# A change to a kernel

A Trainium2 kernel in raw Bass. Each change is traced through the code before it is run; then its result is given, and at the end why.

## The inputs

From the reference program:

~~~python
kernel_name = 'mk_flamingo_gated_d1_seqx_r4_0e9701'
~~~

The reference program's inputs, by name, type and shape:

~~~text
x: float32 [8, 256, 256]
ctx_1024: float32 [8, 256, 256]
mask_BxSxS2_ik1: int32 [8, 256, 256]
g_xattn: float32 [1]
g_ffn: float32 [1]
L0_xattn_Wq: float32 [256, 256]
L0_xattn_bq: float32 [256]
L0_xattn_Wk: float32 [256, 256]
L0_xattn_bk: float32 [256]
L0_xattn_Wv: float32 [256, 256]
L0_xattn_bv: float32 [256]
L0_xattn_ln_gamma: float32 [256]
L0_xattn_ln_beta: float32 [256]
L0_ffn_wqkv: float32 [2, 256, 1536]
L0_ffn_q_scale: float32 [2, 64]
L0_ffn_k_scale: float32 [2, 64]
L0_ffn_wo: float32 [2, 512, 256]
L0_ffn_ln_g: float32 [2, 256]
L0_ffn_ln_b: float32 [2, 256]
L0_ffn_w1: float32 [2, 256, 1364]
L0_ffn_b1: float32 [2, 1364]
L0_ffn_w2: float32 [2, 682, 256]
L0_ffn_b2: float32 [2, 256]
~~~

## The kernel

This version passes the check below. Parts that the changes do not touch are left out, as marked.

~~~python
from contextlib import ExitStack
import concourse.bass as bass
from concourse import mybir
P = 128
F32 = mybir.dt.float32
F32R = mybir.dt.float32r
I32 = mybir.dt.int32
ALU = mybir.AluOpType
ACT = mybir.ActivationFunctionType
AX = mybir.AxisListType
NEG = -1.0e30
LN_EPS = 1e-5
# ... lines 13 to 16 left out
def wait(eng, semaphore, value):
    if isinstance(value, int) and value <= 0:
        return
    eng.wait_ge(semaphore, value)
def wait_apart(eng, passed, *waits):
    for semaphore, value in waits:
        wait(eng, semaphore, value)
    eng.sem_inc(passed, 1)
def build(nc, x, ctx_in, mask, g_xattn, g_ffn, Wq, bq, Wk, bk, Wv, bv, ln_gamma, ln_beta,
          wqkv, q_scale, k_scale, wo, ln_g, ln_b, w1, b1, w2, b2, rot_tab, win_mask, ident_in, shift_in, out):
    NB, S, D = x.shape
    T = S // P
    KC = D // P
# ... lines 30 to 37 left out
    GT = P // 2
    W1C = 2 * HF + GT + HT
    STEPS = DEPTH * NB
    XSCALE = float(D) ** -0.5
    YTC = S + 3
    NS, SB = 4, 3
    assert S == 2 * P and D == 2 * P and DEPTH == 2
    xmid = nc.dram_tensor("xmid", [NB, P, T * D], F32, kind="Internal").ap()
    ystream = nc.dram_tensor("ystream", [STEPS, P, T * D], F32, kind="Internal").ap()
    st = ExitStack()
    with st:
        def sb(name, shape, dt=F32):
            return st.enter_context(nc.sbuf_tensor(name, shape, dt))
        def sem(name):
            return st.enter_context(nc.semaphore(name))
        wqkv_hl = [sb(f"wqkv_{n}", [P, KC, 3 * INNER], F32R) for n in ("hi", "lo")]
        wo_hl = [sb(f"wo_{n}", [P, PAIRS, D], F32R) for n in ("hi", "lo")]
        w1_hl = [sb(f"w1_{n}", [P, KC, W1C], F32R) for n in ("hi", "lo")]
        w2_hl = [sb(f"w2_{n}", [P, HC, D], F32R) for n in ("hi", "lo")]
# ... lines 57 to 64 left out
        bv_bc = sb("bv_bc", [P, D])
        gam_bc = sb("gam_bc", [P, D])
        bet_bc = sb("bet_bc", [P, D])
        b2_bc = [sb(f"b2_bc{l}", [P, D]) for l in range(DEPTH)]
# ... lines 69 to 73 left out
        XTILES = 17
        arena = sb("arena", [P, XTILES + 3, T * D])
        x_in, c_in, m_raw, x_res, xn, xnT, cT, xqT, xkT, xv, mbias, xs, xp, xpT, xc, x_mid, y_new = (
            arena[:, i, :].rearrange("p (t d) -> p t d", t=T) for i in range(XTILES))
        m_in = m_raw.bitcast(I32)
        wq_sb, wk_sb, wv_sb = (arena[:, XTILES + i, :].rearrange("p (k d) -> p k d", k=KC) for i in range(3))
        x1b, yo, xm_res = (arena[:, XTILES + i, :].rearrange("p (t d) -> p t d", t=T) for i in range(3))
        raw = arena[:, 0:XTILES, :].rearrange("p i n -> p (i n)")
        cols = [0]
        for c in (KC * 3 * INNER, PAIRS * D, KC * W1C, HC * D):
            cols.append(cols[-1] + c)
        assert cols[-1] <= XTILES * T * D
        wqkv_raw, wo_raw, w1_raw, w2_raw = (
            raw[:, cols[i]:cols[i + 1]].rearrange("p (k n) -> p k n", k=k)
            for i, k in enumerate((KC, PAIRS, KC, HC)))
# ... lines 89 to 95 stand in the diff
        turned = sb("turned", [P, 3 * 2 * INNER])
        t1 = turned[:, 0:T * 2 * INNER].rearrange("p (t n) -> p t n", t=T)
        t2 = turned[:, T * 2 * INNER:3 * 2 * INNER]
        sqb = sb("sqb", [P, 2 * INNER])
# ... lines 100 to 109 left out
        x1 = sb("x1", [P, T, D])
# ... lines 111 to 115 left out
        hn = sb("hn", [P, T, D])
# ... lines 117 to 122 left out
        assert W1C <= 3 * T * D and HC * D <= 4 * 3 * P
# ... lines 124 to 126 left out
        def halves(i):
            return ps[:, i, :].rearrange("p (t n) -> p t n", t=2)
        ident_loaded, wx_in, cst_in, rot_in, cst2_in, wa_in, wb_in, wc_in = (
            sem(n) for n in ("ident_loaded", "wx_in", "cst_in", "rot_in", "cst2_in", "wa_in", "wb_in", "wc_in"))
# ... lines 131 to 136 stand in the diff
        touch_set, q1_done, u_last = sem("touch_set"), sem("q1_done"), sem("u_last")
        dve_passed, pool_passed = sem("dve_passed"), sem("pool_passed")
        x_loaded, c_loaded, m_loaded, xres_loaded = (
            sem(n) for n in ("x_loaded", "c_loaded", "m_loaded", "xres_loaded"))
        xmid_stored, y_stored = sem("xmid_stored"), sem("y_stored")
        stats, var, eps_add, rstd_done = (
            [sem(f"{n}_{k}") for k in ("x", "ctx", "mid")] for n in ("stats", "var", "eps", "rstd"))
        (xn_done, c_tr, xn_tr, cT_done, xnT_done, k_mm, q_mm, v_mm, kT_x, qT_x,
         v_x, s_mm, mb_done, smax, nbx, exp_x, rlx, p_tr, pT_x, ctx_mm, xc_done, tn_done, tg_done,
         xmid_done, xrb_done, y_done_x) = (sem(n) for n in (
             "xn_done", "c_tr", "xn_tr", "cT_done", "xnT_done", "k_mm", "q_mm",
             "v_mm", "kT_x", "qT_x", "v_x", "s_mm", "mb_done", "smax", "nbx", "exp_x", "rlx", "p_tr",
             "pT_x", "ctx_mm", "xc_done", "tn_done", "tg_done", "xmid_done", "xrb_done", "y_done_x"))
        ynext_in, yres_in, xm_in, res_stored = (
            sem(n) for n in ("ynext_in", "yres_in", "xm_in", "res_stored"))
        (y_tr, sh_mm, yT_high, yT_done, qk_mm, v_mm2, sq_done, ss_done, ssc_done, rn_done, rot_done, sum_done, ksum_done,
         ks_done, v_done, o_high, hT_high, u_raw, u_high, qk_tr, q_done, k_done, s_mm2, mn_done, e_done, rl_done,
         pn_done, pt_tr, pT_done, pv_mm, o_done, wo_mm, x1_done, hbn_a, hbn, heps, hrstd, hneg_done, hshift_done, hn_done, h_tr,
         hT_done, up_mm, gl_done, u_done, xb_done, dn_mm, yo_done, res_done) = (sem(n) for n in (
# ... lines 156 to 162 left out
        def rows(ap):
            return ap.rearrange("(t p) d -> p t d", p=P)
# ... lines 165 to 173 left out
        def raws(l):
            if l == 0:
                return [turned[:].rearrange("p (k n) -> p k n", k=KC), kT[:],
                        arena[:, 0:8, :].rearrange("p (k i) n -> p k (i n)", k=KC)[:, :, 0:W1C],
                        pT[:].rearrange("p a n -> p (a n)")[:, 0:HC * D].rearrange("p (k n) -> p k n", k=HC)]
            return [wqkv_raw, wo_raw, w1_raw, w2_raw]
        def pieces(l, part):
# ... lines 181 to 187 left out
            if part == "wb":
# ... lines 189 to 202 left out
        def _(sp):
            def load_x(b):
                sp.dma_start(x_in, rows(x[b])).then_inc(x_loaded, 16)
            def load_c(b):
                sp.dma_start(c_in, rows(ctx_in[b])).then_inc(c_loaded, 16)
            def load_m(b):
                sp.dma_start(m_in, rows(mask[b])).then_inc(m_loaded, 16)
            sp.dma_start(ident[:], ident_in).then_inc(ident_loaded, 16)
            load_c(0)
            load_x(0)
            for w, dst in ((Wk, wk_sb), (Wv, wv_sb), (Wq, wq_sb)):
                sp.dma_start(dst, w.rearrange("(k p) n -> p k n", p=P)).then_inc(wx_in, 16)
            load_m(0)
            small = [(bqk[:, 0, :], bq.rearrange("(m p) -> p m", p=P)),
# ... lines 217 to 219 left out
                     (bet_bc[:], ln_beta.partition_broadcast(P)),
# ... lines 221 to 227 left out
            for l in range(DEPTH):
# ... lines 229 to 231 left out
                for half in range(2):
                    o = half * HID
                    q = half * GT
                    small += [(b1_sb[:, l, half, 0:HC - 1],
                               b1[l, o:o + HID - HT].rearrange("(c p) -> p c", p=P)),
                              (b1_sb[q:q + HT, l, half, HC - 1:HC],
                               b1[l, o + HID - HT:o + HID].unsqueeze(1))]
            assert 16 * len(small[12:]) == CONSTS
            for dst, src in small[:7]:
                sp.dma_start(dst, src, allow_slow_non_contiguous=True).then_inc(cst_in, 16)
            def load_layer(l, part):
                wqkv_to, wo_to, w1_to, w2_to = raws(l)
                if part == 0:
                    sp.dma_start(wqkv_to, wqkv[l].rearrange("(k p) n -> p k n", p=P)).then_inc(wa_in, 16)
                elif part == 1:
                    sp.dma_start(wo_to, wo[l].rearrange("(k p) n -> p k n", p=P)).then_inc(wa_in, 16)
                elif part == 2:
                    w1_of = w1[l].rearrange("(k p) n -> p k n", p=P)
                    for to, of, n in ((0, 0, HF), (HF, HID, HF), (2 * HF, HF, GT), (2 * HF + GT, HID + HF, HT)):
                        sp.dma_start(w1_to[:, :, to:to + n], w1_of[:, :, of:of + n]).then_inc(wb_in, 16)
                else:
                    sp.dma_start(w2_to[:, 0:HC - 1, :],
                                 w2[l, 0:HID - HT, :].rearrange("(c p) n -> p c n", p=P)).then_inc(wc_in, 16)
                    sp.dma_start(w2_to[0:HT, HC - 1, :], w2[l, HID - HT:HID, :]).then_inc(wc_in, 16)
            def load_constants(which):
# ... lines 257 to 281 stand in the diff
                    load_layer(0, 1)
                    for dst, src in small[7:12]:
# ... lines 284 to 305 stand in the diff
                if la is not None:
                    wait(sp, x1_done, s)
                    sp.dma_start(flat(y_res), ystream[s]).then_inc(yres_in, 16)
                    if not (isinstance(s, int) and s == STEPS - 1):
                        wait(sp, y_tr, s + 1)
                        if la == 0:
# ... lines 312 to 314 left out
                        sp.dma_start(flat(y_next), ystream[s + 1]).then_inc(ynext_in, 16)
                if lf == 1:
                    sp.wait_ge(res_done, f)
                    sp.dma_start(arena[:, XTILES + 2, :], xmid[f - NB]).then_inc(xm_in, 16)
                if lf is not None:
                    sp.wait_ge(res_done, s)
                    sp.dma_start(rows(out[f - NB]) if lf else ystream[f + NB].rearrange("p (t d) -> p t d", t=T),
# ... lines 322 to 325 left out
        def _(pe):
            mm = nc.tensor.matmul
            def transpose_rows(src, b):
                for k in range(KC):
                    for t in range(T):
                        last = nc.tensor.transpose(bank(b)[:, k * S + t * P:k * S + t * P + P],
                                                   src[:, t, k * P:(k + 1) * P], ident[:])
# ... lines 333 to 338 left out
            def project_T(w, src, b, done):
                for m in range(KC):
                    for k in range(KC):
                        last = mm(bank(b)[:, m * S:(m + 1) * S], w[:, k, m * P:(m + 1) * P],
                                  src[:, k, :], start=(k == 0), stop=(k == KC - 1))
                last.then_inc(done, 1)
# ... lines 345 to 361 left out
            def weigh_values(b):
# ... lines 363 to 365 left out
                for qt in range(T):
                    for kt in range(T):
                        last = mm(bank(7)[:, qt * D:(qt + 1) * D], xpT[:, kt, qt * P:(qt + 1) * P],
                                  xv[:, kt, :], start=(kt == 0), stop=(kt == T - 1))
                last.then_inc(ctx_mm, 1)
            def turn(b, project, weigh, finish, ahead):
                if not project:
                    return
                if project:
# ... lines 375 to 377 left out
                    pe.wait_ge(xn_done, T * (b + 1))
                    wait(pe, xnT_done, b)
                    transpose_rows(xn, 1).then_inc(xn_tr, 1)
                if weigh:
                    score(b - 1)
                if project:
                    if isinstance(b, int) and b == 0:
# ... lines 385 to 387 left out
                    project_T(wk_sb, cT, 2, k_mm)
                    wait(pe, v_x, b)
                    for t in range(T):
                        for k in range(KC):
                            last = mm(bank(4)[:, t * D:(t + 1) * D], cT[:, k, t * P:(t + 1) * P],
                                      wv_sb[:, k, :], start=(k == 0), stop=(k == KC - 1))
                    last.then_inc(v_mm, 1)
                if weigh:
                    transpose_probs(b - 1)
                if project:
                    pe.wait_ge(xnT_done, b + 1)
                    wait(pe, qT_x, KC * b)
                    project_T(wq_sb, xnT, 3, q_mm)
# ... lines 401 to 426 left out
            def step(s, la, lf):
                f = s - 1
                def project(t, parts):
                    i = 0 if t == 0 else 3
                    if t == 0 and 0 in parts:
                        pe.wait_ge(yT_done, s + 1)
                        if isinstance(s, int) and s == 0:
# ... lines 434 to 439 left out
                    for j in parts:
# ... lines 441 to 445 left out
                        if t == 0 and isinstance(s, int) and s in (0, NB):
                            pe.wait_ge(wa_low, FIRST * la + j + 1)
# ... lines 448 to 454 left out
                def up(c):
                    i = 5 + c % 2
                    if c == 0:
                        pe.wait_ge(hT_done, s)
                        if lf == 1 or (isinstance(s, int) and s == 1):
# ... lines 460 to 462 left out
                    if c < 2:
                        pe.wait_ge(o_done, PAIRS * s)
                        if c == 1 and la is not None:
# ... lines 466 to 520 left out
                def down(n):
# ... lines 522 to 524 left out
                    o = bank(7)[:, t * D:(t + 1) * D]
# ... lines 526 to 533 left out
                def shift_rows():
# ... lines 535 to 537 left out
                    mm(o[:, 0, :], shift[:, 0:P], x1[:, 0, P:D], start=True, stop=True)
                    mm(o[:, 1, :], shift[:, 0:P], x1[:, 1, P:D], start=True, stop=False)
                    mm(o[:, 1, :], shift[:, P:2 * P], x1[:, 0, P:D], start=False, stop=True).then_inc(sh_mm, 1)
                A, F = la is not None, lf is not None
                first = isinstance(s, int) and s == 0
# ... lines 543 to 587 left out
                if A:
# ... lines 589 to 596 left out
                    for h in range(HEADS + 1):
# ... lines 598 to 604 left out
                        if isinstance(s, int) and s == 1 and h == HEADS - 1:
# ... lines 606 to 610 left out
                    if not (isinstance(s, int) and s == STEPS - 1):
# ... lines 612 to 616 left out
                if A:
                    pe.wait_ge(mn_done, T * HEADS * (s + 1))
                    if isinstance(s, int) and s in (0, NB):
                        pe.wait_ge(wa_low, FIRST * (la + 1))
                    if isinstance(s, int) and s == 1:
                        pe.wait_ge(b1_done, 6)
                    for t in range(T):
                        for c in range(PAIRS):
                            if t == 0:
                                pe.wait_ge(o_done, PAIRS * s + c + 1)
                            last = split_product(bank(2)[:, t * D:(t + 1) * D],
# ... lines 628 to 632 left out
        def _(act):
            A = nc.scalar.activation
            def high_part(l, part, i):
                loaded, made = {"wa": (wa_in, wa_high), "wb": (wb_in, wb_high), "wc": (wc_in, wc_high)}[part]
                act.wait_ge(loaded, 16 * {"wa": 2, "wb": WB_PARTS, "wc": 2}[part] * (l + 1))
                if l and part == "wa":
                    act.wait_ge(wo_mm, NB)
                if l and part == "wc":
                    act.wait_ge(dn_mm, NB)
                if part == "wb":
                    act.wait_ge(w1_scaled, KC * l + i + 1)
                    if l:
                        act.wait_ge(up_mm, HC * NB)
                full, high, low = pieces(l, part)[i]
                A(high, full, ACT.Copy).then_inc(made, 1)
                if part == "wc" and i == 1:
                    A(w2_hl[0][GT:GT + HT, HC - 1, :], full, ACT.Copy).then_inc(w2_copied, 1)
            def turn(b, project, weigh, finish, ahead):
                def projected(i):
                    mm_done, done, dst, j = ((k_mm, kT_x, xkT, 1), (q_mm, qT_x, xqT, 0))[i]
                    act.wait_ge(mm_done, b + 1)
                    wait(act, s_mm, b)
                    if isinstance(b, int) and b == 0:
                        act.wait_ge(cst_in, 16 * 7)
                    for m in range(KC):
                        A(dst[:, m, :], halves(2 + i)[:, m, :], ACT.Identity,
                          bias=bqk[:, j, m:m + 1]).then_inc(done, 1)
                if project:
                    act.wait_ge(c_tr, b + 1)
                    wait(act, v_mm, b)
                    A(cT, halves(0), ACT.Copy).then_inc(cT_done, 1)
# ... lines 664 to 669 stand in the diff
                    wait(act, p_tr, b - 1)
                    for t in range(T):
                        A(xp[:, t, :], xs[:, t, :], ACT.Exp, bias=xnb[:, t:t + 1], scale=XSCALE,
# ... lines 673 to 678 stand in the diff
                    A(xpT, halves(6), ACT.Copy).then_inc(pT_x, 1)
                if 2 <= b < 2 + FIRST:
                    high_part(0, "wa", b - 2)
                elif b == 6:
                    high_part(0, "wc", 0)
# ... lines 684 to 697 stand in the diff
                A(dst, halves(0), ACT.Copy).then_inc(yT_high, 1)
            def between(b):
                if b == 1:
                    A(tg[:], g_in[:], ACT.Tanh).then_inc(tanh_done, 1)
                    act.wait_ge(touch_set, 1)
# ... lines 703 to 708 stand in the diff
                f = s - 1
                def squares(t, j):
                    act.wait_ge(qk_mm, 2 * (T * s + t) + j + 1)
                    wait(act, ss_done, 2 * (T * s + t) + j - 1)
# ... lines 713 to 718 left out
                def gelu(c):
# ... lines 720 to 722 left out
                    if c < HC - 1:
                        A(gl[:, c % 2, :], ps[:, 5 + c % 2, S:2 * S], ACT.Gelu,
                          bias=b1_sb[:, lf, 1, c:c + 1]).then_inc(gl_done, 1)
                    else:
                        A(gl[0:r, c % 2, :], ps[GT:GT + r, 5 + c % 2, 0:S], ACT.Gelu,
                          bias=b1_sb[GT:GT + r, lf, 1, c:c + 1]).then_inc(gl_done, 1)
# ... lines 729 to 741 left out
                def exps(h):
# ... lines 743 to 746 left out
                    for t, (a, b) in enumerate(((0, P), (P, 3 * P))):
                        A(pr[:, h % NS, a:b], sm[:, h % NS, a:b], ACT.Exp, bias=mn[:, h, t:t + 1],
                          scale=-1.0, accum_out=ls[:, h, t:t + 1]).then_inc(e_done, 1)
# ... lines 750 to 757 left out
                if isinstance(s, int) and s == NB:
                    for i in range(FIRST):
                        high_part(1, "wa", i)
                def normalise_rows():
# ... lines 762 to 765 left out
                    for t in range(T):
                        for i, half in enumerate((x1[:, t, 0:P], bank(7)[:, t * P:(t + 1) * P])):
                            last = A(hn[:, t, i * P:(i + 1) * P], half, ACT.Identity,
                                     bias=hmr[:, t:t + 1], scale=hrs[:, t:t + 1])
                    last.then_inc(hn_done, 1)
                if la is not None:
# ... lines 772 to 776 left out
                if la is not None:
# ... lines 778 to 784 left out
                if la is not None:
# ... lines 786 to 790 left out
                if la is not None:
# ... lines 792 to 794 left out
                if la is not None:
# ... lines 796 to 801 left out
                    high_u(3)
                if la is not None:
                    keys_T(1)
# ... lines 805 to 810 stand in the diff
                    exps(1)
                    for h in range(HEADS):
                        if h + 2 < HEADS:
                            exps(h + 2)
# ... lines 815 to 822 stand in the diff
                if isinstance(s, int) and s == NB:
                    high_part(1, "wc", 0)
                    high_part(1, "wc", 1)
            run_steps(act, step)
        @block.vector
        def _(dve):
            V = nc.vector
            V.memset(nhalf[:], -0.5).then_inc(nhalf_set, 1)
            V.memset(table_touch[:], 0.0).then_inc(touch_set, 1)
            def statistics(kind, n, values):
                for t in range(T):
                    V.bn_stats(xst[:, kind, t, :], values[:, t, :]).then_inc(stats[kind], 1)
# ... lines 835 to 845 stand in the diff
                dve.wait_ge(var[1], T * (b + 1))
                for t in range(T):
                    V.scalar_tensor_tensor(xc[:, t, :], halves(7)[:, t, :], xmv[:, 1, t, 0:1], gam_bc[:],
                                           ALU.subtract, ALU.mult).then_inc(xc_done, 1)
            def add_context(b):
                dve.wait_ge(xc_done, T * (b + 1))
# ... lines 852 to 876 stand in the diff
                                    ALU.add).then_inc(v_x, 1)
                if weigh:
                    wait_apart(dve, dve_passed, (s_mm, b), (mb_done, b),
                               (exp_x, T * (b - 1)))
                    for t in range(T):
                        V.tensor_tensor_reduce(xs[:, t, :], halves(5)[:, t, :], mbias[:, t, :], 1.0, NEG,
                                               ALU.add, ALU.max, xmx[:, t:t + 1]).then_inc(smax, 1)
                    dve.wait_ge(smax, T * b)
                    V.tensor_scalar(xnb[:], xmx[:], -XSCALE, None, ALU.mult).then_inc(nbx, 1)
                if project:
                    dve.wait_ge(m_loaded, 16 * (b + 1))
                    wait(dve, smax, T * b)
                    V.tensor_scalar(mbias, m_in, 0, NEG, ALU.is_equal, ALU.mult).then_inc(mb_done, 1)
# ... lines 890 to 898 stand in the diff
                dve.wait_ge(made, n * l + i + 1)
                V.tensor_tensor(low, full, high.bitcast(F32), ALU.subtract).then_inc(ready, 1)
            def fold_offset(l):
                dve.wait_ge(b1_mm, l + 1)
                sums = ps[:, b1_bank[l], 0:2 * HC].rearrange("p (h c) -> p h c", h=2)
                V.tensor_tensor(b1_sb[:, l, :, 0:HC - 1], b1_sb[:, l, :, 0:HC - 1], sums[:, :, 0:HC - 1],
                                ALU.add).then_inc(b1_done, 1)
                for half, q in enumerate((0, GT)):
                    b = b1_sb[q:q + HT, l, half, HC - 1:HC]
                    V.tensor_tensor(b, b, sums[q:q + HT, 0, HC - 1:HC], ALU.add).then_inc(b1_done, 1)
            def low_yT(n):
                dve.wait_ge(yT_high, n)
                hi, lo = (p[:].rearrange("p (k c) -> p k c", c=YTC)[:, :, 0:S] for p in yT)
                V.tensor_tensor(lo, halves(0), hi.bitcast(F32), ALU.subtract).then_inc(yT_done, 1)
            def between(b):
                if b == 2:
                    dve.wait_ge(tanh_done, 1)
                    V.tensor_scalar(gam_bc[:], gam_bc[:], tg[:, 0:1], None, ALU.mult).then_inc(prep_done, 1)
                    V.tensor_scalar(bet_bc[:], bet_bc[:], tg[:, 0:1], None, ALU.mult).then_inc(prep_done, 1)
# ... lines 918 to 926 left out
            def step(s, la, lf):
                f = s - 1
                def norms(t, j):
                    dve.wait_ge(sq_done, 2 * (T * s + t) + j + 1)
                    wait(dve, rn_done, T * (s - 1) + t + 1 if not isinstance(s, int) or s else 0)
                    V.tensor_reduce(ss[:, t, j * HEADS:(j + 1) * HEADS],
                                    sqb[:, j * INNER:(j + 1) * INNER].rearrange("p (h d) -> p h d", d=DH),
                                    AX.X, ALU.add).then_inc(ss_done, 1)
# ... lines 935 to 938 left out
                def rotate_cos(t):
                    wait(dve, qk_tr, 2 * (T * (s - 1) + t + 1) if not isinstance(s, int) or s else 0)
                    qk, a1, _ = turned_parts(t)
                    tc = tc_sb[la][:, t].unsqueeze(2).to_broadcast([P, 2, HEADS, DH])
                    V.tensor_tensor(a1, qk, tc, ALU.mult)
                def rotate_sin(t):
# ... lines 945 to 947 left out
                    ts = ts_sb[la][:, t].unsqueeze(2).to_broadcast([P, 2, HEADS, DH])
                    V.tensor_tensor(a2[:, :, :, 0:H], qk[:, :, :, H:DH], ts[:, :, :, 0:H], ALU.mult)
                    V.tensor_tensor(a2[:, :, :, H:DH], qk[:, :, :, 0:H], ts[:, :, :, H:DH], ALU.mult)\
                        .then_inc(rot_done, 1)
                def add_queries(t):
                    dve.wait_ge(rot_done, T * s + t + 1)
                    V.tensor_tensor(t1[:, t, 0:INNER], t1[:, t, 0:INNER], t2[:, 0:INNER],
                                    ALU.add).then_inc(sum_done, 1)
                def add_both(t):
                    dve.wait_ge(rot_done, T * s + t + 1)
                    V.tensor_tensor(t1[:, t, :], t1[:, t, :], t2, ALU.add).then_inc(sum_done, 1)
                def scale_heads(t):
# ... lines 960 to 964 left out
                    by = rn[:, t, :].unsqueeze(2).to_broadcast([P, 2 * HEADS, DH])
                    V.tensor_tensor(heads, heads, by, ALU.mult).then_inc(ks_done, 1)
                def low_hT():
                    dve.wait_ge(hT_high, s)
                    V.tensor_tensor(hT[1][:], halves(7), hT[0][:].bitcast(F32), ALU.subtract).then_inc(hT_done, 1)
                def gated(c):
# ... lines 971 to 975 left out
                    V.scalar_tensor_tensor(u_full[c % 4][0:r, :], ps[0:r, 5 + c % 2, 0:S],
                                           b1_sb[0:r, lf, 0, c:c + 1], gl[0:r, c % 2, :],
                                           ALU.add, ALU.mult).then_inc(u_raw, 1)
                def high_last_u():
                    c, r = HC - 1, hrows[HC - 1]
                    dve.wait_ge(u_raw, HC * s)
                    V.tensor_copy(u[0][0:r, c, :], u_full[c % 4][0:r, :]).then_inc(u_last, 1)
                def low_oT(pair):
                    dve.wait_ge(o_high, PAIRS * s + pair + 1)
                    V.tensor_tensor(oT[1][:, pair, :], bank(5 + pair % 2)[:, 0:S],
                                    oT[0][:, pair, :].bitcast(F32), ALU.subtract).then_inc(o_done, 1)
                def row_min(h):
                    wait_apart(dve, dve_passed, (s_mm2, HEADS * s + h + 1),
                               (e_done, T * (HEADS * s + max(0, h - NS + 1))))
                    for t, (a, b) in enumerate(((0, P), (P, 3 * P))):
                        V.tensor_tensor_reduce(sm[:, h % NS, a:b], bank(h % SB)[:, a:b], wmask[:, a:b], 1.0,
                                               -NEG, ALU.add, ALU.min, mn[:, h, t:t + 1]).then_inc(mn_done, 1)
                def row_sum(h):
                    dve.wait_ge(e_done, T * (HEADS * s + h + 1))
                    wait(dve, pn_done, T * HEADS * s)
                    V.reciprocal(rl[:, h, :], ls[:, h, :]).then_inc(rl_done, 1)
                A, F = la is not None, lf is not None
                def shifted_halves(t):
                    return (x1[:, t, 0:P], bank(7)[:, t * P:(t + 1) * P])
                def row_statistics():
                    dve.wait_ge(sh_mm, s)
                    for t in range(T):
                        for i, half in enumerate(shifted_halves(t)):
                            V.bn_stats(hst[:, t, i, :], half).then_inc(hbn_a, 1)
                    wait(dve, heps, f)
                    wait(dve, hneg_done, f)
                    for t in range(T):
                        wait_apart(dve, dve_passed, (hbn_a, 2 * (T * f + t + 1)))
                        V.bn_aggr(hmv[:, t, :], hst[:, t, :, :]).then_inc(hbn, 1)
                def queries_T():
                    dve.wait_ge(qk_tr, 2 * (T * s + 1) + 1)
                    wait(dve, s_mm2, HEADS * s)
                    V.tensor_copy(qT[:, :, P:S], bank(3).rearrange("p (c n) -> p c n", c=PAIRS)).then_inc(q1_done, 1)
                def add_down():
# ... lines 1015 to 1017 left out
                    V.tensor_tensor(yo, halves(7), x1b, ALU.add).then_inc(yo_done if lf else res_done, 1)
                    if lf == 1:
                        dve.wait_ge(yo_done, s - NB)
                        dve.wait_ge(xm_in, 16 * (s - NB))
                        V.scalar_tensor_tensor(yo, yo, tg[:, 1:2], xm_res,
                                               ALU.mult, ALU.add).then_inc(res_done, 1)
                start = isinstance(s, int) and s == 0
                if isinstance(s, int) and s == NB:
# ... lines 1026 to 1052 left out
                    add_both(1)
                if F:
                    gated(2)
                if A:
# ... lines 1057 to 1066 stand in the diff
                    queries_T()
                if F:
                    gated(5)
                    high_last_u()
                if start:
                    dve.wait_ge(cst2_in, CONSTS)
                    fold_offset(0)
                if A:
                    row_min(0)
# ... lines 1076 to 1083 stand in the diff
                        if h + 3 < HEADS:
                            row_min(h + 3)
                        if h >= 4 and h % 2 == 0:
                            low_oT((h - 4) // 2)
# ... lines 1088 to 1093 stand in the diff
                    if isinstance(s, int) and s == 1:
                        fold_offset(1)
# ... lines 1096 to 1101 stand in the diff
                    wait(dve, hn_done, s)
                    wait(dve, xb_done, s)
                    V.tensor_tensor(x1[:], halves(2), y_res[:], ALU.add).then_inc(x1_done, 1)
            run_steps(dve, step)
        @block.gpsimd
        def _(pool):
            G = nc.gpsimd
            pool.wait_ge(nhalf_set, 1)
            def rstd(var, dst, a, b, after_a):
                G.tensor_scalar(dst, var, LN_EPS, 1.0, ALU.add, ALU.mult).then_inc(a, 1)
                pool.wait_ge(a, after_a)
                G.tensor_tensor(dst, dst, nhalf[:, 0:T], ALU.pow).then_inc(b, 1)
            def rstd_x(kind, n):
                wait_apart(pool, pool_passed, (var[kind], T * (n + 1)))
                rstd(xmv[:, kind, :, 1], xrs[:, kind, :], eps_add[kind], rstd_done[kind], n + 1)
            def input_rstd(n):
                wait_apart(pool, pool_passed, (xn_done, T * n))
                rstd_x(0, n)
                G.tensor_scalar(xmr[:], xmv[:, 0, :, 0], -1.0, 1.0, ALU.mult, ALU.mult).then_inc(x_neg, 1)
                pool.wait_ge(rstd_done[0], n + 1)
                pool.wait_ge(x_neg, n + 1)
                G.tensor_tensor(xmr[:], xmr[:], xrs[:, 0, :], ALU.mult).then_inc(x_shift, 1)
            def square_sums(b):
                wait_apart(pool, pool_passed, (exp_x, T * (b + 1)))
                G.tensor_tensor(xl2[:], xl[:], xl[:], ALU.mult).then_inc(rlx, 1)
                pool.wait_ge(rlx, b + 1)
                G.tensor_scalar(xl2[:], xl2[:], LN_EPS, 1.0, ALU.mult, ALU.mult).then_inc(xle_done, 1)
            def low_part(l, part, i):
                made, ready, n = {"wa": (wa_high, wa_low, FIRST), "wc": (wc_high, wc_low, 2)}[part]
# ... lines 1131 to 1151 stand in the diff
                    turning_tables(1)
# ... lines 1153 to 1159 stand in the diff
                    low_part(0, "wc", 0)
                    low_part(0, "wc", 1)
            def turning_tables(l):
                pool.wait_ge(rot_in, 16 * 5)
                H = DH // 2
                sc = qks[:, l, :].rearrange("p (a d) -> p a d", a=2).unsqueeze(1).to_broadcast([P, T, 2, DH])
                cos, sin = (rtab[:, :, i, :].rearrange("p t (a d) -> p t a d", a=2) for i in range(2))
                G.tensor_tensor(tc_sb[l][:], cos, sc, ALU.mult).then_inc(prep_done, 1)
                G.tensor_tensor(ts_sb[l][:, :, :, 0:H], sin[:, :, :, 0:H], sc[:, :, :, H:DH],
                                ALU.mult).then_inc(prep_done, 1)
                G.tensor_tensor(ts_sb[l][:, :, :, H:DH], sin[:, :, :, H:DH], sc[:, :, :, 0:H],
                                ALU.mult).then_inc(prep_done, 1)
            def between(b):
                if b == 2:
                    for part in (*yT, *u):
                        G.memset(part[:].bitcast(F32), 0.0).then_inc(zeros_set, 1)
                    for part in w2_hl:
                        G.memset(part[:, HC - 1, :].bitcast(F32), 0.0).then_inc(zeros_set, 1)
# ... lines 1178 to 1180 left out
            def step(s, la, lf):
                f = s - 1
                def inverse_norms(t):
                    wait_apart(pool, pool_passed, (ss_done, 2 * (T * s + t + 1)))
                    G.tensor_scalar(ss[:, t, :], ss[:, t, :], L2_EPS2, 1.0, ALU.max, ALU.mult)\
# ... lines 1186 to 1188 left out
                    G.tensor_tensor(rn[:, t, :], ss[:, t, :], nhalf[:], ALU.pow).then_inc(rn_done, 1)
                def add_keys(t):
                    pool.wait_ge(rot_done, T * s + t + 1)
                    G.tensor_tensor(t1[:, t, INNER:2 * INNER], t1[:, t, INNER:2 * INNER], t2[:, INNER:2 * INNER],
                                    ALU.add).then_inc(ksum_done, 1)
                def low_u(c):
                    if c < HC - 1:
                        pool.wait_ge(u_high, (HC - 1) * f + c + 1)
                    else:
                        wait_apart(pool, pool_passed, (u_done, HC * f + HC - 1))
# ... lines 1199 to 1201 left out
                    G.tensor_tensor(low, u_full[c % 4][0:r, :], u[0][0:r, c, :].bitcast(F32),
                                    ALU.subtract).then_inc(u_done, 1)
                def scale_w1(l):
                    wait_apart(pool, pool_passed, (b1_mm, l + 1))
                    w1_in = raws(l)[2]
                    for k in range(KC):
                        G.tensor_scalar(w1_in[:, k, :], w1_in[:, k, :], lgb[:, l, 0, k:k + 1], 1.0,
                                        ALU.mult, ALU.mult).then_inc(w1_scaled, 1)
                def normalise(h):
                    wait_apart(pool, pool_passed, (rl_done, HEADS * s + h + 1))
                    for t, (a, b) in enumerate(((0, P), (P, 3 * P))):
                        G.tensor_scalar(pr[:, h % NS, a:b], pr[:, h % NS, a:b], rl[:, h, t:t + 1], 1.0,
                                        ALU.mult, ALU.mult).then_inc(pn_done, 1)
                if lf is not None:
                    wait_apart(pool, pool_passed, (hbn, T * s),
                                                (hn_done, f))
                    rstd(hmv[:, :, 1], hrs[:], heps, hrstd, s)
                    G.tensor_scalar(hmr[:], hmv[:, :, 0], -1.0, 1.0, ALU.mult, ALU.mult).then_inc(hneg_done, 1)
                    pool.wait_ge(hrstd, s)
                    pool.wait_ge(hneg_done, s)
                    G.tensor_tensor(hmr[:], hmr[:], hrs[:], ALU.mult).then_inc(hshift_done, 1)
                start = isinstance(s, int) and s == 0
                if la is not None:
                    inverse_norms(0)
                    add_keys(0)
# ... lines 1227 to 1234 stand in the diff
                    G.tensor_tensor(x1b, x1[:], b2_bc[lf][:].unsqueeze(1).to_broadcast([P, T, D]),
                                    ALU.add).then_inc(xb_done, 1)
                if lf is not None:
                    for c in range(HC):
                        low_u(c)
                    wait_apart(pool, pool_passed, (u_done, HC * s))
                if la is not None:
                    for h in range(HEADS):
# ... lines 1243 to 1248 stand in the diff
                    low_part(1, "wc", 0)
                    low_part(1, "wc", 1)
            run_steps(pool, step)
CONSTS = 16 * 16
# ... lines 1253 to 1279 left out
def kernel(**inputs):
# ... lines 1281 to 1285 left out
    arrays.update(rot_tab=tab, win_mask=win, identity=eye, row_shift=down)
    nc = bacc.Bacc("TRN2", target_bir_lowering=False, num_devices=1, dynamic_dma_scratch_size=8192)
    args = [nc.dram_tensor(n, a.shape, mybir.dt.from_np(a.dtype), kind="ExternalInput").ap()
            for n, a in arrays.items()]
    out = nc.dram_tensor("out", arrays['x'].shape, F32, kind="ExternalOutput").ap()
# ... lines 1291 to 1293 left out
~~~

## The check

Each version is built for the chip and then run in the instruction-level simulator with its race detector on. The run must end, and the outputs must be finite and agree with the reference within bounds. A version can fail by a data race, a semaphore race, a deadlock, NaN or inf, wrong values, a read of memory that it has not written, or a refusal by the build. The simulator fills memory that was never written with NaN and refuses most reads of bytes that still belong to an earlier tile.

## Change 1, to the kernel above

~~~diff
--- before.py
+++ after.py
@@ -89,7 +89,7 @@
         xst = sb("xst", [P, 3, T, 6])
         xmv = sb("xmv", [P, 3, T, 2])
         xrs = sb("xrs", [P, 3, T])
-        xmx, xnb, xl, xl2, xmr = (sb(n, [P, T]) for n in ("xmx", "xnb", "xl", "xl2", "xmr"))
+        xmx, xnb, xl, xl2, xmr, mid_mr = (sb(n, [P, T]) for n in ("xmx", "xnb", "xl", "xl2", "xmr", "mid_mr"))
         y_next = sb("y_next", [P, T, D])
         y_res = sb("y_res", [P, T, D])
         yT = [sb(f"yT_{n}", [P, KC * YTC], F32R) for n in ("hi", "lo")]
@@ -131,6 +131,7 @@
         wa_high, wb_high, wc_high = sem("wa_high"), sem("wb_high"), sem("wc_high")
         wa_low, wb_low, wc_low = sem("wa_low"), sem("wb_low"), sem("wc_low")
         x_neg, x_shift, xle_done = sem("x_neg"), sem("x_shift"), sem("xle_done")
+        mid_neg, mid_shift = sem("mid_neg"), sem("mid_shift")
         w2_copied = sem("w2_copied")
         b1_mm, b1_done, w1_scaled = sem("b1_mm"), sem("b1_done"), sem("w1_scaled")
         zeros_set, nhalf_set, tanh_done, prep_done = sem("zeros_set"), sem("nhalf_set"), sem("tanh_done"), sem("prep_done")
@@ -257,25 +258,29 @@
                 for dst, src in which:
                     sp.dma_start(dst, src, allow_slow_non_contiguous=True).then_inc(cst2_in, 16)
             def turn(b, project, weigh, finish, ahead):
-                if ahead:
-                    sp.wait_ge(xn_done, T * (b + 1))
-                    load_x(b + 1)
-                if b == NB - 1:
-                    first_input()
-                if finish:
-                    wait(sp, xmid_done, b - 2)
-                    sp.dma_start(x_res, rows(x[b - 2])).then_inc(xres_loaded, 16)
+                if b == NB:
+                    for semaphore, count in ((xn_tr, NB), (q_mm, NB), (k_mm, NB), (v_mm, NB), (mb_done, NB)):
+                        sp.wait_ge(semaphore, count)
+                    load_layer(0, 2)
                 if ahead:
                     sp.wait_ge(c_tr, b + 1)
                     load_c(b + 1)
                 if finish:
-                    sp.wait_ge(xmid_done, b - 1)
-                    sp.dma_start(xmid[b - 2], arena[:, 15, :]).then_inc(xmid_stored, 16)
-                    sp.wait_ge(y_done_x, T * (b - 1))
-                    sp.dma_start(ystream[b - 2], arena[:, 16, :]).then_inc(y_stored, 16)
+                    wait(sp, xmid_done, b - 2)
+                    sp.dma_start(x_res, rows(x[b - 2])).then_inc(xres_loaded, 16)
+                if b >= 3:
+                    sp.wait_ge(y_done_x, T * (b - 2))
+                    store_y(b - 3)
                 if ahead:
                     sp.wait_ge(mb_done, b + 1)
                     load_m(b + 1)
+                if b + 2 < NB:
+                    sp.wait_ge(xn_done, T * (b + 2))
+                    load_x(b + 2)
+                if b == NB - 1:
+                    first_input()
+                if 2 <= b <= NB:
+                    store_mid(b - 2)
                 if b == 0:
                     load_layer(0, 0)
                 if b == 1:
@@ -284,22 +289,29 @@
                         sp.dma_start(dst, src, allow_slow_non_contiguous=True).then_inc(rot_in, 16)
                 if b == 2:
                     load_layer(0, 3)
-                if b == NB:
-                    for semaphore, count in ((xn_tr, NB), (q_mm, NB), (k_mm, NB), (v_mm, NB), (mb_done, NB)):
-                        sp.wait_ge(semaphore, count)
-                    load_layer(0, 2)
                 if 3 <= b < 7:
                     n = 4 * (b - 3)
                     load_constants(small[12:][n:n + 4])
+            def store_y(n):
+                sp.dma_start(ystream[n], arena[:, 16, :]).then_inc(y_stored, 16)
+            def store_mid(n):
+                sp.wait_ge(xmid_done, n + 1)
+                sp.dma_start(xmid[n], arena[:, 15, :]).then_inc(xmid_stored, 16)
             def first_input():
                 sp.wait_ge(y_stored, 16)
                 sp.dma_start(flat(y_next), ystream[0]).then_inc(ynext_in, 16)
+            sp.wait_ge(xn_done, T)
+            load_x(1)
             run_x(sp, turn)
-            sp.wait_ge(y_stored, 16 * NB)
-            sp.wait_ge(xmid_stored, 16 * NB)
+            sp.wait_ge(y_stored, 16 * (NB - 1))
             def step(s, la, lf):
                 f = s - 1
                 if isinstance(s, int) and s == 1:
+                    store_mid(NB - 1)
+                    sp.wait_ge(y_done_x, T * NB)
+                    store_y(NB - 1)
+                    sp.wait_ge(xmid_stored, 16 * NB)
+                    sp.wait_ge(y_stored, 16 * NB)
                     sp.wait_ge(wb_low, KC)
                     for part in (2, 0, 1, 3):
                         load_layer(1, part)
@@ -664,6 +676,8 @@
                     act.wait_ge(xn_tr, b + 1)
                     wait(act, q_mm, b)
                     A(xnT, halves(1), ACT.Copy).then_inc(xnT_done, 1)
+                if b >= 3:
+                    normalise_mid(b - 3)
                 if weigh:
                     act.wait_ge(nbx, b)
                     wait(act, rlx, b - 1)
@@ -673,6 +687,8 @@
                           accum_out=xl[:, t:t + 1]).then_inc(exp_x, 1)
                 if project:
                     projected(0)
+                if ahead:
+                    normalise_input(b + 1)
                 if weigh:
                     act.wait_ge(p_tr, b)
                     wait(act, ctx_mm, b - 1)
@@ -684,14 +700,18 @@
                     high_part(0, "wc", 1)
                 if project:
                     projected(1)
-                if ahead:
-                    normalise_input(b + 1)
             def normalise_input(n):
                 act.wait_ge(x_shift, n + 1)
                 wait(act, xn_tr, n)
                 for t in range(T):
                     A(xn[:, t, :], x_in[:, t, :], ACT.Identity, bias=xmr[:, t:t + 1],
                       scale=xrs[:, 0, t:t + 1]).then_inc(xn_done, 1)
+            def normalise_mid(n):
+                act.wait_ge(mid_shift, n + 1)
+                wait(act, y_stored, 16 * n)
+                for t in range(T):
+                    A(y_new[:, t, :], x_mid[:, t, :], ACT.Identity, bias=mid_mr[:, t:t + 1],
+                      scale=xrs[:, 2, t:t + 1]).then_inc(y_done_x, 1)
             def evac_yT(n):
                 act.wait_ge(y_tr, n)
                 dst = yT[0][:].rearrange("p (k c) -> p k c", c=YTC)[:, :, 0:S]
@@ -703,6 +723,8 @@
                 if b == NB:
                     act.wait_ge(zeros_set, ZEROS)
                     evac_yT(1)
+                if b == NB + 1:
+                    normalise_mid(NB - 2)
             normalise_input(0)
             run_x(act, turn, between)
             def step(s, la, lf):
@@ -805,6 +827,9 @@
                 if lf is not None:
                     high_u(4)
                     gelu(5)
+                if isinstance(s, int) and s == 0:
+                    high_part(0, "wb", 0)
+                    high_part(0, "wb", 1)
                 if la is not None:
                     A(table_touch[:, 1:2], table_touch[:, 0:1], ACT.Exp)
                     exps(0)
@@ -815,8 +840,8 @@
                         probs_T(h)
                         if h >= 3 and h % 2:
                             heads_out((h - 3) // 2)
-                        if isinstance(s, int) and s in (0, NB) and h in (3, 5):
-                            high_part(la, "wb", (h - 3) // 2)
+                        if isinstance(s, int) and s == NB and h in (3, 5):
+                            high_part(1, "wb", (h - 3) // 2)
                     if not (isinstance(s, int) and s == STEPS - 1):
                         evac_yT(s + 2)
                     heads_out(PAIRS - 1)
@@ -835,11 +860,6 @@
                 for t in range(T):
                     wait_apart(dve, dve_passed, (stats[kind], T * n + t + 1))
                     V.bn_aggr(xmv[:, kind, t, :], xst[:, kind, t, :]).then_inc(var[kind], 1)
-            def normalised(kind, n, dst, src, done):
-                dve.wait_ge(rstd_done[kind], n + 1)
-                for t in range(T):
-                    V.tensor_scalar(dst[:, t, :], src[:, t, :], xmv[:, kind, t, 0:1], xrs[:, kind, t:t + 1],
-                                    ALU.subtract, ALU.mult).then_inc(done, 1)
             def context(b):
                 dve.wait_ge(ctx_mm, b + 1)
                 statistics(1, b, halves(7))
@@ -852,25 +872,22 @@
                 dve.wait_ge(rstd_done[1], b + 1)
                 dve.wait_ge(xrb_done, b + 1)
                 wait(dve, xmid_stored, 16 * b)
+                wait(dve, y_done_x, T * b)
                 for t in range(T):
                     last = V.scalar_tensor_tensor(x_mid[:, t, :], xc[:, t, :], xrs[:, 1, t:t + 1],
                                                   x_res[:, t, :], ALU.mult, ALU.add)
                 last.then_inc(xmid_done, 1)
             def mid_statistics(b):
                 dve.wait_ge(xmid_done, b + 1)
+                wait(dve, mid_neg, b)
                 statistics(2, b, x_mid)
             def input_statistics(n):
                 dve.wait_ge(x_loaded, 16 * (n + 1))
                 wait(dve, x_neg, n)
                 statistics(0, n, x_in)
-            def normalise_mid(b):
-                wait(dve, y_stored, 16 * b)
-                normalised(2, b, y_new, x_mid, y_done_x)
             def turn(b, project, weigh, finish, ahead):
                 if not weigh and finish:
                     return
-                if finish:
-                    context(b - 2)
                 if weigh:
                     dve.wait_ge(v_mm, b)
                     V.tensor_tensor(xv, halves(4), bv_bc[:].unsqueeze(1).to_broadcast([P, T, D]),
@@ -890,9 +907,9 @@
                 if ahead:
                     input_statistics(b + 1)
                 if finish:
+                    context(b - 2)
                     add_context(b - 2)
                     mid_statistics(b - 2)
-                    normalise_mid(b - 2)
             def low_part(l, part, i):
                 made, ready, n = {"wa": (wa_high, wa_low, FIRST), "wb": (wb_high, wb_low, KC)}[part]
                 full, high, low = pieces(l, part)[i]
@@ -1057,10 +1074,6 @@
                     scale_heads(1)
                 if F:
                     gated(3)
-                if start:
-                    context(NB - 1)
-                    add_context(NB - 1)
-                    mid_statistics(NB - 1)
                 if F:
                     gated(4)
                 if A:
@@ -1076,8 +1089,6 @@
                     row_min(1)
                     row_sum(0)
                     row_min(2)
-                    if start:
-                        normalise_mid(NB - 1)
                     for h in range(HEADS):
                         if h + 1 < HEADS:
                             row_sum(h + 1)
@@ -1088,6 +1099,8 @@
                             if isinstance(s, int) and s in (0, NB):
                                 low_part(la, "wb", (h - 4) // 2)
                     low_oT(PAIRS - 2)
+                    if start:
+                        context(NB - 1)
                 if F:
                     add_down()
                 if A:
@@ -1096,6 +1109,9 @@
                     low_oT(PAIRS - 1)
                     if not (isinstance(s, int) and s == STEPS - 1):
                         low_yT(s + 2)
+                    if start:
+                        add_context(NB - 1)
+                        mid_statistics(NB - 1)
                 if A:
                     dve.wait_ge(wo_mm, s + 1)
                     dve.wait_ge(yres_in, 16 * (s + 1))
@@ -1131,21 +1147,30 @@
                 full, high, low = pieces(l, part)[i]
                 pool.wait_ge(made, n * l + i + 1)
                 G.tensor_tensor(low, full, high.bitcast(F32), ALU.subtract).then_inc(ready, 1)
+            def mid_rstd(n):
+                wait_apart(pool, pool_passed, (y_done_x, T * n))
+                rstd_x(2, n)
+                G.tensor_scalar(mid_mr[:], xmv[:, 2, :, 0], -1.0, 1.0, ALU.mult, ALU.mult).then_inc(mid_neg, 1)
+                pool.wait_ge(rstd_done[2], n + 1)
+                pool.wait_ge(mid_neg, n + 1)
+                G.tensor_tensor(mid_mr[:], mid_mr[:], xrs[:, 2, :], ALU.mult).then_inc(mid_shift, 1)
+            def add_beta(b):
+                pool.wait_ge(xres_loaded, 16 * (b + 1))
+                G.tensor_tensor(x_res, x_res, bet_bc[:].unsqueeze(1).to_broadcast([P, T, D]),
+                                ALU.add).then_inc(xrb_done, 1)
             def context_rstd(b):
                 wait_apart(pool, pool_passed, (var[1], T * (b + 1)), (xle_done, b + 1), (xmid_done, b))
                 G.tensor_tensor(xrs[:, 1, :], xmv[:, 1, :, 1], xl2[:], ALU.add).then_inc(eps_add[1], 1)
                 pool.wait_ge(eps_add[1], b + 1)
                 G.tensor_tensor(xrs[:, 1, :], xrs[:, 1, :], nhalf[:, 0:T], ALU.pow).then_inc(rstd_done[1], 1)
-                pool.wait_ge(xres_loaded, 16 * (b + 1))
-                G.tensor_tensor(x_res, x_res, bet_bc[:].unsqueeze(1).to_broadcast([P, T, D]),
-                                ALU.add).then_inc(xrb_done, 1)
             def turn(b, project, weigh, finish, ahead):
                 if not weigh and finish:
                     return
-                if finish:
-                    context_rstd(b - 2)
                 if ahead:
                     input_rstd(b + 1)
+                if finish:
+                    add_beta(b - 2)
+                    context_rstd(b - 2)
                 if b == 3:
                     turning_tables(0)
                 if b == 4:
@@ -1153,7 +1178,7 @@
                 if weigh:
                     square_sums(b - 1)
                 if finish:
-                    rstd_x(2, b - 2)
+                    mid_rstd(b - 2)
                 if 3 <= b < 3 + FIRST:
                     low_part(0, "wa", b - 3)
                 elif b == 7:
@@ -1227,8 +1252,7 @@
                     inverse_norms(1)
                 if start:
                     scale_w1(0)
-                    context_rstd(NB - 1)
-                    rstd_x(2, NB - 1)
+                    add_beta(NB - 1)
                 def add_offset():
                     pool.wait_ge(x1_done, s)
                     wait(pool, res_done, f)
@@ -1243,6 +1267,14 @@
                         normalise(h)
                 if lf is not None:
                     add_offset()
+                if start:
+                    context_rstd(NB - 1)
+                    rstd_x(2, NB - 1)
+                    pool.wait_ge(rstd_done[2], NB)
+                    pool.wait_ge(y_stored, 16 * (NB - 1))
+                    for t in range(T):
+                        G.tensor_scalar(y_new[:, t, :], x_mid[:, t, :], xmv[:, 2, t, 0:1], xrs[:, 2, t:t + 1],
+                                        ALU.subtract, ALU.mult).then_inc(y_done_x, 1)
                 if isinstance(s, int) and s == 1:
                     scale_w1(1)
                 if isinstance(s, int) and s == NB:
~~~

### Trace

1. The diff in order, without judgement.
 - Adds SBUF `mid_mr` [P, T] and semaphores `mid_neg`, `mid_shift`.
 - SP: `load_layer(0, 2)` moves to the head of turn NB; `load_x` runs one turn earlier; `store_y` lags by three turns; `store_mid(NB-1)` and `store_y(NB-1)` move to step 1; the wait after `run_x` drops to `y_stored` 16*(NB-1).
 - Act: adds `normalise_mid`; moves `normalise_input(b + 1)` earlier; moves the "wb" `high_part` calls of step 0 before `exps(0)`.
 - DVE: drops `normalised`; moves `context` to the end of the turn; adds waits on `y_done_x` and `mid_neg`; splits the last context across the end of step 0.
 - Pool: adds `mid_rstd`, and `add_beta` ahead of `context_rstd`; the last context's work follows the heads, and Pool writes the last `y_new`.

2. `x_in` prefetch. `load_x(1)` waits `xn_done` T. SP turn 0 waits `xn_done` 2T and then loads x[2] (T = 2, so 4). Turn 3 waits 10 and loads x[5]; turn NB-3 loads x[NB-1]. Can this deadlock? `normalise_input(b+1)` in Act turn b needs `x_shift` b+2, hence Pool's `input_rstd(b+1)`, hence DVE's `input_statistics(b+1)`, hence `x_loaded` 16*(b+2), which SP issued in turn b-1. The preload supplies turn 0. Every reader of the old tile has finished, because `xn_done` follows statistics, rstd and normalisation. It closes.

3. Act's new position for `normalise_input`. It waits `xn_tr` b+1, and PE's transpose precedes `score` in turn b. DVE reaches `input_statistics` after `smax` and `mb_done`, neither of which needs Act's later `xpT` copy or `projected(1)`. No cycle appears.

4. `normalise_mid(b-3)` in Act turn b waits `mid_shift` b-2, which Pool makes in turn b-1. At b=3: `mid_shift` 1 comes from `mid_rstd(0)` in Pool turn 2, which needs `var[2]` 2 from DVE turn 2. There `add_context(0)` waits zero on `y_done_x`. At b=6: `normalise_mid(3)` waits `y_stored` 48, meaning `store_y(2)`, issued by SP in turn 5 after `y_done_x` 6, which Act turn 5 produced. It is live.

5. Hazards on the statistics. `mid_rstd(n)` waits `y_done_x` T*n before it rewrites `xrs[:, 2]` and `mid_mr`, so Act's previous reads are over. `mid_statistics(b)` waits `mid_neg` b; that increment comes after Pool waited for `eps_add`, so both the variance and the mean have been read. `add_context(b)` waits `xmid_stored` 16*b and `y_done_x` T*b before overwriting `x_mid`. The formula x*rstd + (-mean*rstd) matches the old subtract-multiply.

6. Does `add_beta(0)` read `bet_bc` before DVE has scaled it in `between(2)`? It used to stand behind `var[1]`. Pool now runs `input_rstd(3)` first, waiting `var[0]` 8, which DVE's `input_statistics(3)` in turn 2 produces. The printed `context` reads scaled `gam_bc` with no `prep_done` wait of its own, and formerly stood first in turn 2. So the completion wait belongs in or near `between(2)`, whose tail is left out. Given that, the `var[0]` chain carries the ordering. It closes on the printed evidence, leaving some doubt.

7. Pool's `context_rstd(b-2)` needs `xle_done` b-1, from `square_sums(b-2)` in the preceding turn. `square_sums(b-1)` rewrites `xl2` only afterwards, behind the `eps_add[1]` wait. `x_res` is loaded after `xmid_done` b-2, and `add_context(b-2)` waits `xrb_done` b-1. Good.

8. `load_layer(0, 2)` writes `arena[:, 0:8]` as two groups of at most three tiles each: tiles 0-2 and 4-6. Does it hit `x_res`, tile 3, still in use? `W1C <= 3 * T * D` keeps it out. `xqT`, tile 7, is also clear. Tiles 0-2 and 4-6 are retired by the same five waits, all met by turn NB-1 work.

9. The tail of `run_x`. SP turn NB+1 waits `y_done_x` T*(NB-1) and stores y[NB-2]. Act supplies those through `between(NB+1)`; the `run_x` body is left out, so that call cannot be read. The operands it needs exist: `mid_rstd(NB-2)` ran in Pool turn NB. SP then has `y_stored` 16*(NB-1), enough for `ystream[0]` and `ystream[1]` in step 0.

10. Moved `high_part(0, "wb", i)`. It waits `wb_in` and `w1_scaled` 1 and 2. `scale_w1(0)` waits `b1_mm` 1 and precedes Pool's head loop. DVE's `fold_offset(0)` also waits `b1_mm` 1 before `row_min(0)`, so `b1_mm` cannot depend on any exponential of `exps`. Act therefore gets past it, and DVE's "wb" `low_part` finds its input ready.

11. Late `context(NB-1)`. It reads bank 7 after `low_oT(PAIRS - 2)`. The printed attention code uses banks 0-2 for scores, 3 for queries, 5 and 6 for outputs, and 2 for the output projection. `shift_rows` uses bank 7, but as step 1's F work on `x1`, whose step 0 write DVE issues after `context`. The banks of the left-out matmuls, `b1_bank` included, are not shown. On printed lines no conflict or circular `xc_done` wait is visible.

12. The end of step 0. Pool: heads, `context_rstd(NB-1)`, then `rstd_x(2, NB-1)` behind `var[2]` T*NB. DVE: `context`, later `add_context`, then `mid_statistics`. Each Pool wait for DVE matches a DVE instruction that, of Pool's work, needs only earlier work. `rstd_x` has no direct `y_done_x` wait here, but `add_context(NB-1)` waited T*(NB-1) before `xmid_done`, so Act's `xrs[:, 2]` reads precede it.

13. Pool's last `y_new` write uses SBUF operands only, legal for an engine that the Trainium skill (PSUM) bars from PSUM. It waits `rstd_done[2]` NB and `y_stored` 16*(NB-1), so the earlier DMA read is over. Its `y_done_x` increments follow all of Act's through that chain, so no lower wait can confuse them.

14. SP step 1 waits `xmid_done` NB and `y_done_x` T*NB, stores, then waits for both stores and `wb_low` before layer 1 weights overwrite the arena. `ystream[NB-1]` is not needed until `y_next` of step NB-2. The stores' full counts are awaited, as the Trainium skill on DMA requires for landed data.

15. Weighing: `mid_mr` adds 8 bytes per partition of data, and it is fully written before Act reads it. The riskiest new access is Pool's early `bet_bc` read, ordered by `var[0]` through `input_rstd`; the late bank 7 read comes next. Remaining risk lies in the left-out `run_x` and PE lines. The forecast is a pass.

Verdict before the run: it passes the check (chance of passing: 77 in 100).

### Result

The version failed with a data race.

~~~text
RaceCondition: Single-core race (core 0)
READ(arena) without proper synchronization with prior op WRITE(arena) which is DVE instruction #25, but this READ is only synchronized with DVE instructions through #22.
Prior Instruction I-4099 : DVE TensorTensor wait:S[v_mm]>=2 out=[dt.float32@arena_set+4608:[[10240, 128], [1, 512]]] in=[dt.float32@ps_set+2048:[[4096, 128], [1, 512]], dt.float32@bv_bc_set:[[256, 128], [0, 2], [1, 256]]] op=AluOpType.add  update:S[v_x]++1
Current Instruction I-372 :  PE Matmult wait:S[v_x]>=1 out=[dt.float32@ps_set+3584:[[4096, 128], [1, 256]]] in=[dt.float32@arena_set+4608:[[10240, 128], [1, 256]], dt.float32@arena_set+6656:[[10240, 128], [1, 128]]] start_tensor_calc=True stop_tensor_calc=False tile_size=(128, 128) tile_position=(0, 0) 
~~~

## Trying a fix

The arena offset 4608 is 9 * 512, so the tile is `xv`. The PE Matmult I-372 writes ps+3584, bank 7, and waits `v_x` >= 1: it is `weigh_values(0)`. The DVE TensorTensor #25, waiting `v_mm` >= 2, is the `xv` write of turn 2, for batch 1. Before the change, `context(b - 2)` headed DVE's turn and waited `ctx_mm` b-1, which also kept this single tile until its old reader had finished. Moving `context` to the turn's end lets turn 2 overwrite `xv` behind `v_mm` 2 alone, so PE may still read batch 0. The repair must supply `ctx_mm` b-1 before the `xv` write; a wait there keeps `context` late. `xs`, `xnb`, `x_mid`, `x_res` and `xl2` have printed waits of their own.

~~~diff
--- before.py
+++ after.py
@@ -890,4 +890,5 @@
                     return
                 if weigh:
+                    wait(dve, ctx_mm, b - 1)
                     dve.wait_ge(v_mm, b)
                     V.tensor_tensor(xv, halves(4), bv_bc[:].unsqueeze(1).to_broadcast([P, T, D]),
~~~

Each `xv` write now follows the matmuls that read its previous contents; at b = 1 the count is zero and `wait` skips it. DVE waited for the same count at the head of turns from 2 on before the change, and `xc_done` T*(b-2) comes from the preceding turn, so no cycle is visible. No space is added. A second fault may be hidden in the late bank 7 read of step 0 or in the left-out `run_x`; a pass remains likelier. Chance of passing: 77 in 100.

The patched version failed with a data race.

~~~text
RaceCondition: Single-core race (core 0)
WRITE(arena) without proper synchronization with prior op WRITE(arena) which is Activation instruction #110, but this WRITE is only synchronized with Activation instructions through #108.
Prior Instruction I-3025 : ACT Activation wait:S[y_stored]>=96 out=[dt.float32@arena_set+8192:[[10240, 128], [1, 256]]] in=[dt.float32@arena_set+7680:[[10240, 128], [1, 256]], dt.float32@mid_mr_set:[[2, 128], [1, 1]], dt.float32@xrs_set+4:[[6, 128], [1, 1]], 0] func=ActivationFunctionType.Identity  update:S[y_done_x]++1
Current Instruction I-3029 : ACT Activation wait:S[y_stored]>=96 out=[dt.float32@arena_set+8192:[[10240, 128], [1, 256]]] in=[dt.float32@arena_set+7680:[[10240, 128], [1, 256]], dt.float32@mid_mr_set:[[2, 128], [1, 1]], dt.float32@xrs_set+4:[[6, 128], [1, 1]], 0] func=ActivationFunctionType.Identity  update:S[y_done_x]++1
~~~

### A second try, on top of the first

The first race is gone, and another that it hid now shows. Both Activation instructions wait `y_stored` >= 96 and write arena+8192, which is 16 * 512, the first half of `y_new`, from `x_mid` at 7680. As 96 is 16 * 6, both are `normalise_mid(6)` at t = 0. One call comes from `between(NB + 1)`, as `NB - 2`; the other from Act's turn, whose `if b >= 3` is also true in turn NB + 1 and passes `b - 3`, the same number; this fits NB = 8. Nothing lies between the two writes, and the repeat also adds T surplus counts to `y_done_x`, so SP's wait for T*NB could pass early. The change added both calls. One has to go: the turn's serves every batch, so the special one in `between` is dropped.

~~~diff
--- before.py
+++ after.py
@@ -724,6 +724,4 @@
                     act.wait_ge(zeros_set, ZEROS)
                     evac_yT(1)
-                if b == NB + 1:
-                    normalise_mid(NB - 2)
             normalise_input(0)
             run_x(act, turn, between)
~~~

Each of the batches 0 to NB-2 is now normalised once by Act and the last by Pool, so `y_done_x` reaches exactly T*NB and each store waits for its own counts. SP's `store_y` and `store_mid` and Pool's `mid_rstd` show no such repeat. The patch adds no wait and no bytes. What remains unproved is the end of step 0, mainly the late bank 7 read beside left-out PE matmuls. Chance of passing: 80 in 100.

The patched version passed the check.

The run of the first try bears out the first part, since the first race is gone there, and the pass bears out the second, since only the repeated call was removed between the two runs. The patched version was not run on a chip. It cures both faults; the added wait forbids only the overlap of the `xv` write with the matmuls that still read its old contents. The body of `run_x` is left out, so that Act's turn and `between` are both called at NB + 1 is read from the message's two writes, not from printed lines. The second cause has two slips: "Nothing lies between the two writes" overlooks the first call's t = 1 write, and the turn's call does not serve "every batch", since Pool normalises batch NB-1.

## Why change 1 failed

The first fault's rule is that an overwrite must be ordered after every earlier reader on another engine. `v_mm` is raised before `transpose_probs`, so it says nothing of the product. `context`'s first line, `dve.wait_ge(ctx_mm, b + 1)`, had protected `xv`. The Trainium skill's architecture page calls unsynced concurrent access to the same memory a real hazard; a chip could mix batch 1 values into batch 0's product (not run).

The second rule: as many producer calls per batch as the waits count (here one), or a count stops naming its batch.

The trace in hindsight. No step asked which buffers the call `context(b - 2)` had protected at the head of DVE's turn; step 6 noted its old place, but only for `gam_bc` and `bet_bc`. The write `V.tensor_tensor(xv, halves(4), ...)` and the read `xv[:, kt, :]` in `weigh_values` are both printed, so step 15 was wrong to place the remaining risk in the left-out `run_x` and PE lines and to rank the `bet_bc` read as the riskiest access.

Step 9 was also too easy. It asked only whether the call in `between` is reached, not whether Act's turn already makes it. The repeat brings `y_done_x` to T × NB before Pool's last write, which undoes step 13's claim that no lower wait can be confused. It also undoes step 12's claim that the wait for T × (NB-1) puts all of Act's `xrs[:, 2]` reads before `rstd_x(2, NB-1)`, since the repeat's reads lie beyond that count. The run of the first try showed the repeat as two unordered writes of `y_new`; the patched version makes the call once.

To carry over. When a call that begins with a semaphore wait is moved later on its queue, check every buffer written in the gap for readers on other engines that only that wait had ordered. When a call is added in a hook beside a turn, count its semaphore increments against those the turn already makes.
